# A change to a kernel

A Trainium2 kernel in raw Bass. Each change is traced through the code before it is run; then its result is given, and at the end why.

## The kernel

This version passes the check below. Parts that the changes do not touch are left out, as marked.

~~~python
from contextlib import ExitStack
import concourse.bass as bass
from concourse import mybir
F32 = mybir.dt.float32
F32R = mybir.dt.float32r
ALU = mybir.AluOpType
ACT = mybir.ActivationFunctionType
P = 128
D = 128
BLOCK = 512
TILES = BLOCK // P
PER_CHUNK = 2
RAW_RING = 8
RING = 4
LAG = 3
LAYERS = 3
BRANCHES = 2
LN_EPS = 1e-5
LN_STEPS = 10
FIRST_PASS = {"mlp": (0, 1, 2), "merge": 3, "turn": 6, "aux": 7, "pair": lambda n: 8 + n // 3}
SECOND_PASS = {"mlp": (0, 2, 4), "merge": 6, "turn": 9, "aux": 10, "pair": lambda n: 11 + n * 3 // 4}
def plan(steps):
    by_chunk = {}
    for chunk, step in steps:
        by_chunk.setdefault(chunk, []).append(step)
    return by_chunk
def two_layer_graph_kernel(nc, x, adj_t, x2, square_w, small_w, basis_w, row_w, pair_w, out):
    N = x.shape[0]
    NODE_TILES = N // P
    BLOCKS = N // BLOCK
    CHUNKS = NODE_TILES // PER_CHUNK
    K = basis_w.shape[0]
    QK = BLOCK // D
    QUARTERS = K // QK
    BANKS = TILES * QUARTERS
    AUX = D + K
    PAIRS = BLOCKS // 2
    MERGE = BRANCHES * LAYERS * D
    SUM_STEPS = QUARTERS + 1
    LATE = CHUNKS - BLOCK // P // PER_CHUNK
    opening = ([(0, c) for c in range(LATE)] + [(1, c) for c in range(LATE - 2)]
               + [(0, c) for c in range(LATE, CHUNKS)] + [(1, c) for c in range(LATE - 2, CHUNKS)])
    END_OF_0 = opening.index((0, CHUNKS - 1))
    x_tiles = x.rearrange("(t p) d -> p t d", p=P)
    x2_tiles = x2.rearrange("(t p) d -> p t d", p=P)
    out_tiles = out.rearrange("(b t p) d -> b p t d", p=P, t=TILES)
    x0_dram = nc.dram_tensor("x0_kept", (P, NODE_TILES, D), F32, kind="Internal").ap()
    node_b_dram = nc.dram_tensor("node_b_kept", (P, NODE_TILES, D), F32, kind="Internal").ap()
    def tiles_of(g):
        return slice(g * TILES, (g + 1) * TILES)
    with ExitStack() as ctx:
        def sb(name, shape, dt=F32, within=ctx):
            return within.enter_context(nc.sbuf_tensor(name, shape, dt))
        def sem(name):
            return ctx.enter_context(nc.semaphore(name))
# ... lines 56 to 58 left out
        h_hi = sb("h_hi", [P, NODE_TILES, D], F32R)
        h_lo = sb("h_lo", [P, NODE_TILES, D], F32R)
# ... lines 61 to 70 left out
        rows = sb("rows", [P, D + BRANCHES])
# ... lines 72 to 76 left out
        x0_new = sb("x0_new", [P, TILES, D])
        normed = sb("normed", [P, TILES, D])
        node_b_new = sb("node_b_new", [P, TILES, D])
        h2t_hi = sb("h2t_hi", [P, BLOCK], F32R)
        h2t_lo = sb("h2t_lo", [P, BLOCK], F32R)
        node = sb("node", [P, TILES, K])
        prod = sb("prod", [P, QUARTERS, QK, D])
        psums = sb("psums", [P, QK, D])
        halves = sb("halves", [P, TILES, 6])
        stat = sb("stat", [P, 9, TILES])
        var, std, rstd, newton, shift, mean_sum, mean_gap, squares, spare = (stat[:, n, :] for n in range(9))
        with ExitStack() as first_pass:
            x2_hi = sb("x2_hi", [P, NODE_TILES, D], F32R, first_pass)
            x2_lo = sb("x2_lo", [P, NODE_TILES, D], F32R, first_pass)
        x0 = sb("x0", [P, NODE_TILES, D])
        node_b = sb("node_b", [P, NODE_TILES, D])
        biased_y = node_b_new
        out_buf = [x0_new, normed]
        x2_raw = prod[:].rearrange("p q k f -> p q (k f)")
        bank = [ctx.enter_context(nc.psum_tensor(f"bank{n}", [P, BLOCK], F32)) for n in range(8)]
        acc_h, acc_x2 = bank[0], bank[1]
# ... lines 98 to 100 left out
        merged, turned = bank[4], bank[5]
# ... lines 102 to 104 left out
        lo_ready = sem("lo_ready")
        chunk_used = sem("chunk_used")
        x_in = [sem(f"x_in{g}") for g in range(BLOCKS)]
# ... lines 108 to 114 left out
        ln_step = sem("ln_step")
        ln_root = sem("ln_root")
        normed_ready = sem("normed_ready")
        h_hi_ready = sem("h_hi_ready")
        h_lo_ready = sem("h_lo_ready")
        bm_added = sem("bm_added")
        x2_hi_ready = sem("x2_hi_ready")
        x2_lo_ready = sem("x2_lo_ready")
# ... lines 123 to 139 left out
        h2t_hi_ready = sem("h2t_hi_ready")
        h2t_lo_ready = sem("h2t_lo_ready")
# ... lines 142 to 154 left out
        out_stored = [sem(f"out_stored{n}") for n in range(2)]
        block = ctx.enter_context(nc.Block())
        @block.sync
        def _(sp):
            def load_chunk(sequence, source, c):
                slot = c % RAW_RING
                sp.dma_start(adj_raw[:, slot, :], adj_t[source, c]).then_inc(raw_full[slot], 16)
            def slot_free(blk, c):
                sp.wait_ge(lo_ready, blk * CHUNKS + c - RAW_RING + 1)
            def load_x(g):
                sp.dma_start(y[:, tiles_of(g), :], x_tiles[:, tiles_of(g), :]).then_inc(x_in[g], 16)
            def load_x2(g):
                if g >= QUARTERS:
                    sp.wait_ge(x2_lo_ready, g - QUARTERS + 1)
                slot = g % QUARTERS
                sp.dma_start(x2_raw[:, slot, :].rearrange("p (t d) -> p t d", t=TILES),
                             x2_tiles[:, tiles_of(g), :]).then_inc(x2_in[slot], 16)
            for g in range(BLOCKS):
                load_x(g)
# ... lines 174 to 193 left out
            def load_kept(part, tiles):
                sp.dma_start(x0[:, tiles, :], x0_dram[:, tiles, :]).then_inc(kept_in[part], 16)
                sp.dma_start(node_b[:, tiles, :], node_b_dram[:, tiles, :]).then_inc(kept_in[part], 16)
            LAST = BLOCKS - 1
            for at, (b, c) in enumerate(opening):
                slot_free(BLOCKS, at)
                sp.dma_start(adj_raw[:, at % RAW_RING, :], adj_t[b, c]).then_inc(raw_full[at % RAW_RING], 16)
                if at == RAW_RING + RING:
                    sp.wait_ge(chunk_used, BLOCKS * CHUNKS)
                    sp.wait_ge(x0_stored, 16 * LAST)
                    sp.wait_ge(node_b_stored, 16 * LAST)
                    load_kept(0, slice(0, LAST * TILES))
                if at == 2 * CHUNKS - 4:
                    sp.wait_ge(x0_stored, 16 * BLOCKS)
                    sp.wait_ge(node_b_stored, 16 * BLOCKS)
                    load_kept(1, tiles_of(LAST))
            def store(b, parity):
                sp.wait_ge(out_ready, b + 2)
                sp.dma_start(out_tiles[b], out_buf[parity][:]).then_inc(out_stored[parity], 16)
            def second_pass_block(b, parity):
                for c in range(CHUNKS):
                    slot_free(b + BLOCKS, c)
                    load_chunk(b + BLOCKS, b, c)
                    if c == CHUNKS - 1:
                        store(b - 1, 1 - parity)
# ... lines 219 to 224 left out
            for parity in range(2):
                sp.wait_ge(out_stored[parity], 16 * (PAIRS + 1))
        @block.gpsimd
        def _(pool):
            nc.gpsimd.memset(ln_eps[:], LN_EPS).then_inc(consts, 1)
            nc.gpsimd.memset(ident[:], 0.0).then_inc(consts, 1)
            pool.wait_ge(consts, 2)
            nc.gpsimd.affine_select(out=ident[:], in_=ident[:], compare_op=ALU.not_equal, fill=1.0, base=0,
                                    pattern=[[-1, P]], channel_multiplier=1).then_inc(consts, 1)
            def add_bm(g):
                pool.wait_ge(normed_ready, g + 1)
                bm = rows[:, 0:D].rearrange("p (o d) -> p o d", o=1).to_broadcast([P, TILES, D])
                nc.gpsimd.tensor_tensor(y[:, tiles_of(g), :], y[:, tiles_of(g), :], bm, ALU.add).then_inc(bm_added, 1)
            for g in range(BLOCKS):
                pool.wait_ge(x2_hi_ready, g + 1)
                slot = x2_raw[:, g % QUARTERS, :].rearrange("p (t d) -> p t d", t=TILES)
                nc.gpsimd.tensor_tensor(x2_lo[:, tiles_of(g), :], slot, x2_hi[:, tiles_of(g), :].bitcast(F32),
                                        ALU.subtract).then_inc(x2_lo_ready, 1)
                if g == 0:
                    pool.dma_start(act_f32[:].rearrange("p b n -> p (b n)"), square_w).then_inc(square_in, 16)
# ... lines 245 to 254 left out
            for n in range(QUARTERS):
                cols = slice(n * BLOCK, (n + 1) * BLOCK)
                pool.wait_ge(pair_hi_ready, n + 1)
                nc.gpsimd.tensor_tensor(pair_lo[:, cols], prod[:, n, :, :].rearrange("p k f -> p (k f)"),
                                        pair_hi[:, cols].bitcast(F32), ALU.subtract).then_inc(pair_lo_ready, 1)
            nc.gpsimd.memset(psums[:, 0, 0:1], 0.0).then_inc(sum_step, SUM_STEPS)
            def keep(b):
                pool.wait_ge(x0_ready, b + 1)
                pool.wait_ge(node_ready, b * 2 + 2)
                t = bass.ds(b * TILES, TILES)
                pool.dma_start(x0_dram[:, t, :], x0_new[:]).then_inc(x0_stored, 16)
                pool.dma_start(node_b_dram[:, t, :], node_b_new[:]).then_inc(node_b_stored, 16)
            def sum_tile(b, j):
# ... lines 268 to 270 left out
                pool.wait_ge(sum_step, steps)
                nc.gpsimd.tensor_tensor(psums[:], prod[:, 0], prod[:, 1], ALU.add).then_inc(sum_step, 1)
                for q in range(2, QUARTERS):
                    pool.wait_ge(prod_done, banks + q + 1)
                    pool.wait_ge(sum_step, steps + q - 1)
                    nc.gpsimd.tensor_tensor(psums[:], psums[:], prod[:, q], ALU.add).then_inc(sum_step, 1)
                pool.wait_ge(sum_step, steps + QUARTERS - 1)
                nc.gpsimd.tensor_tensor(psums[:, 0:2], psums[:, 0:2], psums[:, 2:4], ALU.add).then_inc(sum_step, 1)
                pool.wait_ge(sum_step, steps + QUARTERS)
                nc.gpsimd.tensor_tensor(y[:, bass.ds(b * TILES + j, 1), :], psums[:, 0:1], psums[:, 1:2],
                                        ALU.add).then_inc(sum_step, 1)
            with pool.Fori(0, BLOCKS) as b:
                keep(b)
# ... lines 284 to 289 left out
        def _(sc):
            def adj_hi_part(blk, c, held=True):
                rounds = CHUNKS // RAW_RING
                sc.wait_ge(raw_full[c % RAW_RING], (blk * rounds + c // RAW_RING + 1) * 16)
                if held:
                    sc.wait_ge(chunk_used, blk * CHUNKS + c - RING + 1)
                nc.scalar.activation(adj_hi[:, c % RING, :], adj_raw[:, c % RAW_RING, :], ACT.Copy).then_inc(hi_ready, 1)
            def root(g):
                sc.wait_ge(ln_step, g * LN_STEPS + 5)
                nc.scalar.activation(std, var, ACT.Sqrt).then_inc(ln_root, 1)
            def normalize(g, group):
                sc.wait_ge(ln_step, (g + 1) * LN_STEPS)
                for j in range(TILES):
                    done = nc.scalar.activation(normed[:, j, :], group[:, j, :], ACT.Relu,
                                                scale=rstd[:, j:j + 1], bias=shift[:, j:j + 1])
                done.then_inc(normed_ready, 1)
            def take_act(source, br, func, **affine):
                nc.scalar.activation(act_f32[:, br, :], source, func, **affine).then_inc(act_f32_ready[br], 1)
                nc.scalar.activation(act_hi[:, br, :], source, func, **affine).then_inc(act_hi_ready[br], 1)
            def take_acc(b, br):
                if br == 0:
                    sc.wait_ge(acc_h_done, b + 1)
                else:
                    sc.wait_ge(chunk_used, (b + 1) * CHUNKS)
                take_act((acc_h, acc_x2)[br][:], br, ACT.Copy, scale=rows[:, D + br:D + br + 1])
            def mlp_relu(b, layer):
                for br in range(BRANCHES):
                    sc.wait_ge(mlp_done[br], b * LAYERS + layer + 1)
                    at = K + br * LAYERS + layer
                    take_act(mlp_acc[br][:], br, ACT.Relu, bias=small[:, at:at + 1])
            def take_turned(b):
                sc.wait_ge(turn_done, b + 1)
                nc.scalar.activation(h2t_hi[:], turned[:], ACT.Copy).then_inc(h2t_hi_ready, 1)
            def take_aux(b):
                sc.wait_ge(sum_step, (b * TILES + 1) * SUM_STEPS)
                for half in range(2):
                    got = mlp_acc[half][:, 0:2 * AUX].rearrange("p (t c) -> p t c", t=2)
                    t = slice(2 * half, 2 * half + 2)
                    sc.wait_ge(aux_done, b * 2 + half + 1)
                    nc.scalar.activation(node_b_new[:, t, :], got[:, :, 0:D], ACT.Copy)
                    nc.scalar.activation(node[:, t, :], got[:, :, D:AUX], ACT.Copy).then_inc(node_ready, 1)
            def node_work(b, at):
                return plan([(LAG - 1, lambda: take_acc(b, 0)), (LAG - 1, lambda: take_acc(b, 1))]
                            + [(LAG + at["mlp"][n], lambda n=n: mlp_relu(b, n)) for n in range(LAYERS)]
                            + [(LAG + at["merge"], lambda: root(b + BLOCKS)),
                               (LAG + at["merge"] + 1, lambda: normalize(b + BLOCKS, x0_new[:])),
                               (LAG + at["turn"], lambda: take_turned(b)),
                               (LAG + at["aux"], lambda: take_aux(b))])
            sc.wait_ge(consts, 3)
            nc.scalar.activation(spare[:, 0:1], ln_eps[:], ACT.Sqrt)
            def first_part(g):
                sc.wait_ge(x2_in[g % QUARTERS], (g // QUARTERS + 1) * 16)
                nc.scalar.activation(x2_hi[:, tiles_of(g), :],
                                     x2_raw[:, g % QUARTERS, :].rearrange("p (t d) -> p t d", t=TILES),
                                     ACT.Copy).then_inc(x2_hi_ready, 1)
                root(g)
                if g > 0:
                    sc.wait_ge(h_lo_ready, g)
                normalize(g, y[:, tiles_of(g), :])
                sc.wait_ge(normed_ready, g + 1)
                nc.scalar.activation(h_hi[:, tiles_of(g), :], normed[:], ACT.Copy).then_inc(h_hi_ready, 1)
            first_part(0)
            for c in range(CHUNKS):
                adj_hi_part(0, c, held=c >= RING)
                if c % 2 == 1 and c // 2 + 1 < BLOCKS:
                    first_part(c // 2 + 1)
                if c == 8:
                    sc.wait_ge(square_in, 16)
                    nc.scalar.activation(square_hi[:], act_f32[:].rearrange("p b n -> p (b n)"),
                                         ACT.Copy).then_inc(square_hi_ready, 1)
                if c == 10:
                    sc.wait_ge(small_in, 16)
                    nc.scalar.activation(aux_hi[:, D:AUX], small[:, 0:K], ACT.Copy).then_inc(aux_hi_ready, 1)
                    sc.wait_ge(w1b_done, 1)
                    nc.scalar.activation(aux_hi[:, 0:D], bank[2][:, 0:D], ACT.Copy).then_inc(aux_hi_ready, 1)
            sc.wait_ge(scale_ready, 1)
            sc.wait_ge(square_lo_ready, 1)
            def pair_hi_part():
                sc.wait_ge(pair_in, 16)
                for n in range(QUARTERS):
                    nc.scalar.activation(pair_hi[:, n * BLOCK:(n + 1) * BLOCK],
                                         prod[:, n, :, :].rearrange("p k f -> p (k f)"),
                                         ACT.Copy).then_inc(pair_hi_ready, 1)
            pair_hi_part()
            with sc.Fori(0, BLOCKS - 1) as b:
# ... lines 375 to 379 left out
            def y_hi_part(g):
                sc.wait_ge(sum_step, (g * TILES + TILES + 1) * SUM_STEPS)
                sc.wait_ge(chunk_used, BLOCKS * CHUNKS)
                nc.scalar.activation(y_hi[:, tiles_of(g), :], y[:, tiles_of(g), :], ACT.Copy).then_inc(y_hi_ready, 1)
            def take_accy(b, parity, chunks):
                sc.wait_ge(chunk_used, chunks)
                nc.scalar.activation(act_f32[:, parity, :], acc_y[parity][:], ACT.Copy).then_inc(accy_out, 1)
            work = node_work(BLOCKS - 1, SECOND_PASS)
            for at in range(2 * CHUNKS):
# ... lines 389 to 395 left out
                if at == 2 * CHUNKS - 1:
                    take_accy(0, 0, BLOCKS * CHUNKS + END_OF_0 + 1)
            def second_pass_block(b, parity):
                for c in range(CHUNKS):
                    adj_hi_part(b + BLOCKS, c)
                    if c == LAG - 1:
                        take_accy(b - 1, 1 - parity, (b + BLOCKS) * CHUNKS)
# ... lines 403 to 407 left out
        def _(ve):
            def adj_lo_part(blk, c, held=True):
                ve.wait_ge(hi_ready, blk * CHUNKS + c + 1)
                if held:
                    ve.wait_ge(chunk_used, blk * CHUNKS + c - RING + 1)
                nc.vector.tensor_tensor(adj_lo[:, c % RING, :], adj_raw[:, c % RAW_RING, :],
                                        adj_hi[:, c % RING, :].bitcast(F32), ALU.subtract).then_inc(lo_ready, 1)
            def row_moments(g, group):
                at = g * LN_STEPS
                for j in range(TILES):
                    done = nc.vector.bn_stats(halves[:, j, :], group[:, j, :])
                done.then_inc(ln_step, 1)
                ve.wait_ge(ln_step, at + 1)
                nc.vector.tensor_tensor(mean_sum, halves[:, :, 1], halves[:, :, 4], ALU.add)
                nc.vector.tensor_tensor(mean_gap, halves[:, :, 1], halves[:, :, 4], ALU.subtract)
                nc.vector.tensor_tensor(squares, halves[:, :, 2], halves[:, :, 5], ALU.add).then_inc(ln_step, 1)
                ve.wait_ge(ln_step, at + 2)
                nc.vector.scalar_tensor_tensor(mean_gap, mean_gap, 0.25, mean_gap, ALU.mult,
                                               ALU.mult).then_inc(ln_step, 1)
                ve.wait_ge(ln_step, at + 3)
                nc.vector.scalar_tensor_tensor(squares, squares, 1.0 / D, mean_gap, ALU.mult,
                                               ALU.add).then_inc(ln_step, 1)
                ve.wait_ge(ln_step, at + 4)
                nc.vector.tensor_scalar(var, squares, LN_EPS, None, ALU.add).then_inc(ln_step, 1)
            def row_scale(g):
                at = g * LN_STEPS + 5
                ve.wait_ge(ln_root, g + 1)
                nc.vector.reciprocal(rstd, std).then_inc(ln_step, 1)
                ve.wait_ge(ln_step, at + 1)
                nc.vector.tensor_tensor(newton, rstd, rstd, ALU.mult).then_inc(ln_step, 1)
                ve.wait_ge(ln_step, at + 2)
                nc.vector.scalar_tensor_tensor(newton, newton, -0.5, var, ALU.mult, ALU.mult).then_inc(ln_step, 1)
                ve.wait_ge(ln_step, at + 3)
                nc.vector.scalar_tensor_tensor(rstd, newton, 1.5, rstd, ALU.add, ALU.mult).then_inc(ln_step, 1)
                ve.wait_ge(ln_step, at + 4)
                nc.vector.scalar_tensor_tensor(shift, mean_sum, -0.5, rstd, ALU.mult,
                                               ALU.mult).then_inc(ln_step, 1)
            def act_lo_part(b, n):
                for br in range(BRANCHES):
                    ve.wait_ge(act_f32_ready[br], b * (LAYERS + 1) + n + 1)
                    ve.wait_ge(act_hi_ready[br], b * (LAYERS + 1) + n + 1)
                    nc.vector.tensor_tensor(act_lo[:, br, :], act_f32[:, br, :], act_hi[:, br, :].bitcast(F32),
                                            ALU.subtract).then_inc(act_lo_ready[br], 1)
            def add_residual(b):
                ve.wait_ge(merge_done, b + 1)
                ve.wait_ge(sum_step, (b * TILES + 1) * SUM_STEPS)
                nc.vector.tensor_tensor(x0_new[:], merged[:].rearrange("p (t d) -> p t d", t=TILES),
                                        y[:, bass.ds(b * TILES, TILES), :], ALU.add).then_inc(x0_ready, 1)
                ve.wait_ge(x0_ready, b + 1)
                row_moments(b + BLOCKS, x0_new[:])
            def h2t_lo_part(b):
                ve.wait_ge(h2t_hi_ready, b + 1)
                nc.vector.tensor_tensor(h2t_lo[:], turned[:], h2t_hi[:].bitcast(F32),
                                        ALU.subtract).then_inc(h2t_lo_ready, 1)
            def weigh(b, n):
                j, q = n // QUARTERS, n % QUARTERS
                ve.wait_ge(pair_done, b * BANKS + n + 1)
                ve.wait_ge(node_ready, b * 2 + j // 2 + 1)
                ve.wait_ge(sum_step, (b * TILES + j) * SUM_STEPS + max(q, 1))
                coef = node[:, j, q * QK:(q + 1) * QK].rearrange("p (k o) -> p k o", o=1).to_broadcast([P, QK, D])
                nc.vector.tensor_tensor(prod[:, q], pair_acc[q][:].rearrange("p (k f) -> p k f", k=QK), coef,
                                        ALU.mult).then_inc(prod_done, 1)
            def node_work(b, at, end):
                return plan([(LAG, lambda: act_lo_part(b, 0))]
                            + [(LAG + at["mlp"][n], lambda n=n: act_lo_part(b, n + 1)) for n in range(LAYERS)]
                            + [(LAG + at["merge"], lambda: add_residual(b)),
                               (LAG + at["merge"] + 1, lambda: row_scale(b + BLOCKS)),
                               (LAG + at["turn"], lambda: h2t_lo_part(b))]
                            + [(min(LAG + at["pair"](n), end), lambda n=n: weigh(b, n)) for n in range(BANKS)])
            nc.vector.memset(spare[:, 1:2], 0.0).then_inc(prod_done, 1)
            nc.vector.memset(spare[:, 2:3], 0.0).then_inc(out_ready, 1)
            for parity in range(2):
                nc.vector.memset(shift[:, parity:parity + 1], 0.0).then_inc(out_stored[parity], 16)
            def first_part(g):
                ve.wait_ge(x_in[g], 16)
                row_moments(g, y[:, tiles_of(g), :])
                row_scale(g)
                ve.wait_ge(h_hi_ready, g + 1)
                nc.vector.tensor_tensor(h_lo[:, tiles_of(g), :], normed[:], h_hi[:, tiles_of(g), :].bitcast(F32),
                                        ALU.subtract).then_inc(h_lo_ready, 1)
            first_part(0)
            for c in range(CHUNKS):
                adj_lo_part(0, c, held=c >= RING)
                if c % 2 == 1 and c // 2 + 1 < BLOCKS:
                    first_part(c // 2 + 1)
            ve.wait_ge(rows_in, 16)
            nc.vector.tensor_scalar(rows[:, D:D + BRANCHES], rows[:, D:D + BRANCHES], 2.0, None,
                                    ALU.add).then_inc(scale_ready, 1)
            ve.wait_ge(square_hi_ready, 1)
            nc.vector.tensor_tensor(square_lo[:], act_f32[:].rearrange("p b n -> p (b n)"),
                                    square_hi[:].bitcast(F32), ALU.subtract).then_inc(square_lo_ready, 1)
            ve.wait_ge(aux_hi_ready, 2)
            nc.vector.tensor_tensor(aux_lo[:, D:AUX], small[:, 0:K], aux_hi[:, D:AUX].bitcast(F32), ALU.subtract)
            nc.vector.tensor_tensor(aux_lo[:, 0:D], bank[2][:, 0:D], aux_hi[:, 0:D].bitcast(F32),
                                    ALU.subtract).then_inc(aux_lo_ready, 1)
            ve.wait_ge(bm_added, BLOCKS)
            with ve.Fori(0, BLOCKS - 1) as b:
# ... lines 505 to 509 left out
            def y_lo_part(g):
                ve.wait_ge(y_hi_ready, g + 1)
                nc.vector.tensor_tensor(y_lo[:, tiles_of(g), :], y[:, tiles_of(g), :],
                                        y_hi[:, tiles_of(g), :].bitcast(F32), ALU.subtract).then_inc(y_lo_ready, 1)
            def finish(b, parity):
                t = bass.ds(b * TILES, TILES)
                ve.wait_ge(back_done, b + 1)
                nc.vector.tensor_tensor(biased_y[:], out_acc[parity][:].rearrange("p (t d) -> p t d", t=TILES),
                                        node_b[:, t, :], ALU.add).then_inc(biased, 1)
                ve.wait_ge(biased, b + 1)
                ve.wait_ge(out_stored[parity], (b - parity) * 8 + 16)
                nc.vector.scalar_tensor_tensor(out_buf[parity][:], biased_y[:], 0.0, x0[:, t, :], ALU.max,
                                               ALU.add).then_inc(out_ready, 1)
            work = node_work(BLOCKS - 1, SECOND_PASS, 2 * CHUNKS - 1)
            for at in range(2 * CHUNKS):
# ... lines 525 to 533 left out
            finish(0, 0)
            def second_pass_block(b, parity):
                for c in range(CHUNKS):
                    adj_lo_part(b + BLOCKS, c)
                    if c == LAG + 2:
                        finish(b - 1, 1 - parity)
# ... lines 540 to 544 left out
        def _(pe):
            def exact(acc, hi, lo, right_hi, right_lo, start, stop):
                nc.tensor.matmul(acc, hi, right_hi, start=start, stop=False)
                nc.tensor.matmul(acc, hi, right_lo, start=False, stop=False)
                return nc.tensor.matmul(acc, lo, right_hi, start=False, stop=stop)
            def times_adj(acc, hi, lo, c, slot):
                for n in range(PER_CHUNK):
                    k = c * PER_CHUNK + n
                    cols = slice(n * BLOCK, (n + 1) * BLOCK)
                    done = exact(acc[:], hi[:, k, :], lo[:, k, :], adj_hi[:, slot, cols], adj_lo[:, slot, cols],
                                 start=(k == 0), stop=(k == NODE_TILES - 1))
                return done
            def first_pass_chunk(blk, c, before=None):
                pe.wait_ge(lo_ready, blk * CHUNKS + c + 1)
                if c == 0 and before is not None:
                    pe.wait_ge(act_hi_ready[0], before * (LAYERS + 1) + 1)
                done = times_adj(acc_h, h_hi, h_lo, c, c % RING)
                if c == CHUNKS - 1:
                    done.then_inc(acc_h_done, 1)
                if c == 0 and before is not None:
                    pe.wait_ge(act_hi_ready[1], before * (LAYERS + 1) + 1)
                times_adj(acc_x2, x2_hi, x2_lo, c, c % RING).then_inc(chunk_used, 1)
            def mlp_layer(b, layer):
                for br in range(BRANCHES):
                    w = slice((br * LAYERS + layer) * D, (br * LAYERS + layer + 1) * D)
                    pe.wait_ge(act_lo_ready[br], b * (LAYERS + 1) + layer + 1)
                    exact(mlp_acc[br][:], square_hi[:, w], square_lo[:, w], act_hi[:, br, :], act_lo[:, br, :],
                          start=True, stop=True).then_inc(mlp_done[br], 1)
            def merge(b):
                for br in range(BRANCHES):
                    pe.wait_ge(act_lo_ready[br], (b + 1) * (LAYERS + 1))
                pe.wait_ge(prod_done, b * BANKS + 1)
                for j in range(TILES):
                    cols = slice(j * P, (j + 1) * P)
                    for br in range(BRANCHES):
                        w = slice(MERGE + br * D, MERGE + (br + 1) * D)
                        done = exact(merged[:, cols], act_hi[:, br, cols], act_lo[:, br, cols], square_hi[:, w],
                                     square_lo[:, w], start=(br == 0), stop=(br == BRANCHES - 1))
                done.then_inc(merge_done, 1)
            def turn(b):
                pe.wait_ge(normed_ready, b + BLOCKS + 1)
                for j in range(TILES):
                    done = nc.tensor.transpose(turned[:, j * P:(j + 1) * P], normed[:, j, :], ident[:])
                done.then_inc(turn_done, 1)
            def aux(b):
                pe.wait_ge(h2t_lo_ready, b + 1)
                for j in range(TILES):
                    at = (j % 2) * AUX
                    cols = slice(j * P, (j + 1) * P)
                    done = exact(mlp_acc[j // 2][:, at:at + AUX], h2t_hi[:, cols], h2t_lo[:, cols], aux_hi[:],
                                 aux_lo[:], start=True, stop=True)
                    if j % 2 == 1:
                        done.then_inc(aux_done, 1)
            def pair_bank(b, n):
                j, q = n // QUARTERS, n % QUARTERS
                cols, part = slice(j * P, (j + 1) * P), slice(q * BLOCK, (q + 1) * BLOCK)
                if n >= QUARTERS:
                    pe.wait_ge(prod_done, b * BANKS + n - QUARTERS + 2)
                exact(pair_acc[q][:], h2t_hi[:, cols], h2t_lo[:, cols], pair_hi[:, part], pair_lo[:, part],
                      start=True, stop=True).then_inc(pair_done, 1)
            def node_work(b, at):
                return plan([(at["mlp"][n], lambda n=n: mlp_layer(b, n)) for n in range(LAYERS)]
                            + [(at["merge"], lambda: merge(b)),
                               (at["turn"], lambda: turn(b)),
                               (at["aux"], lambda: aux(b))]
                            + [(at["pair"](n), lambda n=n: pair_bank(b, n)) for n in range(BANKS)])
            for c in range(CHUNKS):
                if c % 2 == 0:
                    pe.wait_ge(h_lo_ready, c // 2 + 1)
                    pe.wait_ge(x2_lo_ready, c // 2 + 1)
                first_pass_chunk(0, c)
                if c == 4:
                    pe.wait_ge(basis_in, 16)
                    nc.tensor.matmul(bank[2][:, 0:D], basis[:, D:D + P], basis[:, 0:D], start=True,
                                     stop=True).then_inc(w1b_done, 1)
            pe.wait_ge(square_lo_ready, 1)
            pe.wait_ge(aux_lo_ready, 1)
            with pe.Fori(0, BLOCKS - 1) as b:
                work = node_work(b, FIRST_PASS)
                for c in range(CHUNKS):
                    first_pass_chunk(b + 1, c, before=b)
                    if c == FIRST_PASS["pair"](0):
                        pe.wait_ge(pair_lo_ready, QUARTERS)
                    for step in work.get(c, []):
                        step()
            def second_pass_chunk(parity, c, at, used):
                pe.wait_ge(lo_ready, used + 1)
                times_adj(acc_y[parity], y_hi, y_lo, c, at % RING).then_inc(chunk_used, 1)
            def turn_back(b, parity):
                pe.wait_ge(accy_out, b + 1)
                pe.wait_ge(out_ready, b - parity + 1)
                for j in range(TILES):
                    cols = slice(j * P, (j + 1) * P)
                    done = nc.tensor.transpose(out_acc[parity][:, cols], act_f32[:, parity, cols], ident[:])
                done.then_inc(back_done, 1)
            work = node_work(BLOCKS - 1, SECOND_PASS)
            for at, (b, c) in enumerate(opening):
                if c % 2 == 0:
                    pe.wait_ge(y_lo_ready, c // 2 + 1)
                if c == 0:
                    pe.wait_ge(act_hi_ready[b], (BLOCKS - 1) * (LAYERS + 1) + 1)
                second_pass_chunk(b, c, at, BLOCKS * CHUNKS + at)
                for step in work.get(at, []):
                    step()
            turn_back(0, 0)
            def second_pass_block(b, parity):
                for c in range(CHUNKS):
                    second_pass_chunk(parity, c, c, (b + BLOCKS) * CHUNKS + c)
                    if c == 1:
                        turn_back(b - 1, 1 - parity)
# ... lines 655 to 658 left out
def kernel(**inputs):
# ... lines 660 to 662 left out
    def plain(a):
        return np.ascontiguousarray(a)
# ... lines 665 to 685 left out
    args = [nc.dram_tensor(name, a.shape, mybir.dt.from_np(a.dtype), kind="ExternalInput").ap()
            for name, a in arrays.items()]
    out = nc.dram_tensor("out", (n, D), F32, kind="ExternalOutput").ap()
# ... lines 689 to 692 left out
~~~

## The check

Each version is built for the chip and then run in the instruction-level simulator with its race detector on. The run must end, and the outputs must be finite and agree with the reference within bounds. A version can fail by a data race, a semaphore race, a deadlock, NaN or inf, wrong values, a read of memory that it has not written, or a refusal by the build. The simulator fills memory that was never written with NaN and refuses most reads of bytes that still belong to an earlier tile.

## Change 1, to the kernel above

~~~diff
--- before.py
+++ after.py
@@ -16,8 +16,8 @@
 LAYERS = 3
 BRANCHES = 2
 LN_EPS = 1e-5
-LN_STEPS = 10
-FIRST_PASS = {"mlp": (0, 1, 2), "merge": 3, "turn": 6, "aux": 7, "pair": lambda n: 8 + n // 3}
+LN_STEPS = 9
+FIRST_PASS = {"mlp": (1, 2, 3), "merge": 5, "turn": 8, "aux": 10, "pair": lambda n: 11 + n // 4}
 SECOND_PASS = {"mlp": (0, 2, 4), "merge": 6, "turn": 9, "aux": 10, "pair": lambda n: 11 + n * 3 // 4}
 def plan(steps):
     by_chunk = {}
@@ -46,6 +46,10 @@
     out_tiles = out.rearrange("(b t p) d -> b p t d", p=P, t=TILES)
     x0_dram = nc.dram_tensor("x0_kept", (P, NODE_TILES, D), F32, kind="Internal").ap()
     node_b_dram = nc.dram_tensor("node_b_kept", (P, NODE_TILES, D), F32, kind="Internal").ap()
+    BATCHES = (range(0, 1), range(1, 4), range(4, BLOCKS))
+    BATCH_OF = [n for n, groups in enumerate(BATCHES) for _ in groups]
+    def batch_tiles(n):
+        return slice(BATCHES[n][0] * TILES, (BATCHES[n][-1] + 1) * TILES)
     def tiles_of(g):
         return slice(g * TILES, (g + 1) * TILES)
     with ExitStack() as ctx:
@@ -82,9 +86,9 @@
         node = sb("node", [P, TILES, K])
         prod = sb("prod", [P, QUARTERS, QK, D])
         psums = sb("psums", [P, QK, D])
-        halves = sb("halves", [P, TILES, 6])
-        stat = sb("stat", [P, 9, TILES])
-        var, std, rstd, newton, shift, mean_sum, mean_gap, squares, spare = (stat[:, n, :] for n in range(9))
+        halves = sb("halves", [P, NODE_TILES, 6])
+        stat = sb("stat", [P, 8, NODE_TILES])
+        var, std, rstd, newton, mean, mean_gap, squares, spare = (stat[:, n, :] for n in range(8))
         with ExitStack() as first_pass:
             x2_hi = sb("x2_hi", [P, NODE_TILES, D], F32R, first_pass)
             x2_lo = sb("x2_lo", [P, NODE_TILES, D], F32R, first_pass)
@@ -294,15 +298,9 @@
                 if held:
                     sc.wait_ge(chunk_used, blk * CHUNKS + c - RING + 1)
                 nc.scalar.activation(adj_hi[:, c % RING, :], adj_raw[:, c % RAW_RING, :], ACT.Copy).then_inc(hi_ready, 1)
-            def root(g):
-                sc.wait_ge(ln_step, g * LN_STEPS + 5)
-                nc.scalar.activation(std, var, ACT.Sqrt).then_inc(ln_root, 1)
-            def normalize(g, group):
-                sc.wait_ge(ln_step, (g + 1) * LN_STEPS)
-                for j in range(TILES):
-                    done = nc.scalar.activation(normed[:, j, :], group[:, j, :], ACT.Relu,
-                                                scale=rstd[:, j:j + 1], bias=shift[:, j:j + 1])
-                done.then_inc(normed_ready, 1)
+            def root(n, tiles=slice(0, TILES)):
+                sc.wait_ge(ln_step, n * LN_STEPS + 5)
+                nc.scalar.activation(std[:, tiles], var[:, tiles], ACT.Sqrt).then_inc(ln_root, 1)
             def take_act(source, br, func, **affine):
                 nc.scalar.activation(act_f32[:, br, :], source, func, **affine).then_inc(act_f32_ready[br], 1)
                 nc.scalar.activation(act_hi[:, br, :], source, func, **affine).then_inc(act_hi_ready[br], 1)
@@ -319,7 +317,7 @@
                     take_act(mlp_acc[br][:], br, ACT.Relu, bias=small[:, at:at + 1])
             def take_turned(b):
                 sc.wait_ge(turn_done, b + 1)
-                nc.scalar.activation(h2t_hi[:], turned[:], ACT.Copy).then_inc(h2t_hi_ready, 1)
+                nc.scalar.activation(h2t_hi[:], turned[:], ACT.Relu).then_inc(h2t_hi_ready, 1)
             def take_aux(b):
                 sc.wait_ge(sum_step, (b * TILES + 1) * SUM_STEPS)
                 for half in range(2):
@@ -331,28 +329,35 @@
             def node_work(b, at):
                 return plan([(LAG - 1, lambda: take_acc(b, 0)), (LAG - 1, lambda: take_acc(b, 1))]
                             + [(LAG + at["mlp"][n], lambda n=n: mlp_relu(b, n)) for n in range(LAYERS)]
-                            + [(LAG + at["merge"], lambda: root(b + BLOCKS)),
-                               (LAG + at["merge"] + 1, lambda: normalize(b + BLOCKS, x0_new[:])),
+                            + [(LAG + at["merge"], lambda: root(b + len(BATCHES))),
                                (LAG + at["turn"], lambda: take_turned(b)),
                                (LAG + at["aux"], lambda: take_aux(b))])
             sc.wait_ge(consts, 3)
             nc.scalar.activation(spare[:, 0:1], ln_eps[:], ACT.Sqrt)
-            def first_part(g):
+            def x2_hi_part(g):
                 sc.wait_ge(x2_in[g % QUARTERS], (g // QUARTERS + 1) * 16)
                 nc.scalar.activation(x2_hi[:, tiles_of(g), :],
                                      x2_raw[:, g % QUARTERS, :].rearrange("p (t d) -> p t d", t=TILES),
                                      ACT.Copy).then_inc(x2_hi_ready, 1)
-                root(g)
-                if g > 0:
-                    sc.wait_ge(h_lo_ready, g)
-                normalize(g, y[:, tiles_of(g), :])
+            def h_hi_part(g):
                 sc.wait_ge(normed_ready, g + 1)
-                nc.scalar.activation(h_hi[:, tiles_of(g), :], normed[:], ACT.Copy).then_inc(h_hi_ready, 1)
-            first_part(0)
+                nc.scalar.activation(h_hi[:, tiles_of(g), :], normed[:], ACT.Relu).then_inc(h_hi_ready, 1)
+            x2_hi_part(0)
+            root(0, batch_tiles(0))
             for c in range(CHUNKS):
+                g = c // 2
                 adj_hi_part(0, c, held=c >= RING)
-                if c % 2 == 1 and c // 2 + 1 < BLOCKS:
-                    first_part(c // 2 + 1)
+                if c == 0:
+                    h_hi_part(0)
+                if c == 1:
+                    root(1, batch_tiles(1))
+                if c == 5:
+                    root(2, batch_tiles(2))
+                if g + 1 < BLOCKS:
+                    if c % 2 == 0:
+                        x2_hi_part(g + 1)
+                    else:
+                        h_hi_part(g + 1)
                 if c == 8:
                     sc.wait_ge(square_in, 16)
                     nc.scalar.activation(square_hi[:], act_f32[:].rearrange("p b n -> p (b n)"),
@@ -412,36 +417,44 @@
                     ve.wait_ge(chunk_used, blk * CHUNKS + c - RING + 1)
                 nc.vector.tensor_tensor(adj_lo[:, c % RING, :], adj_raw[:, c % RAW_RING, :],
                                         adj_hi[:, c % RING, :].bitcast(F32), ALU.subtract).then_inc(lo_ready, 1)
-            def row_moments(g, group):
-                at = g * LN_STEPS
-                for j in range(TILES):
-                    done = nc.vector.bn_stats(halves[:, j, :], group[:, j, :])
+            def row_stats(n, rows, tiles):
+                at = n * LN_STEPS
+                for j in range(tiles.start, tiles.stop):
+                    done = nc.vector.bn_stats(halves[:, j, :], rows[:, j, :])
                 done.then_inc(ln_step, 1)
                 ve.wait_ge(ln_step, at + 1)
-                nc.vector.tensor_tensor(mean_sum, halves[:, :, 1], halves[:, :, 4], ALU.add)
-                nc.vector.tensor_tensor(mean_gap, halves[:, :, 1], halves[:, :, 4], ALU.subtract)
-                nc.vector.tensor_tensor(squares, halves[:, :, 2], halves[:, :, 5], ALU.add).then_inc(ln_step, 1)
+                halves_t = halves[:, tiles, :]
+                nc.vector.tensor_tensor(mean[:, tiles], halves_t[:, :, 1], halves_t[:, :, 4], ALU.add)
+                nc.vector.tensor_tensor(mean_gap[:, tiles], halves_t[:, :, 1], halves_t[:, :, 4], ALU.subtract)
+                nc.vector.tensor_tensor(squares[:, tiles], halves_t[:, :, 2], halves_t[:, :, 5],
+                                        ALU.add).then_inc(ln_step, 1)
                 ve.wait_ge(ln_step, at + 2)
-                nc.vector.scalar_tensor_tensor(mean_gap, mean_gap, 0.25, mean_gap, ALU.mult,
-                                               ALU.mult).then_inc(ln_step, 1)
+                nc.vector.tensor_scalar(mean[:, tiles], mean[:, tiles], 0.5, None, ALU.mult)
+                nc.vector.scalar_tensor_tensor(mean_gap[:, tiles], mean_gap[:, tiles], 0.25, mean_gap[:, tiles],
+                                               ALU.mult, ALU.mult).then_inc(ln_step, 1)
                 ve.wait_ge(ln_step, at + 3)
-                nc.vector.scalar_tensor_tensor(squares, squares, 1.0 / D, mean_gap, ALU.mult,
-                                               ALU.add).then_inc(ln_step, 1)
+                nc.vector.scalar_tensor_tensor(squares[:, tiles], squares[:, tiles], 1.0 / D, mean_gap[:, tiles],
+                                               ALU.mult, ALU.add).then_inc(ln_step, 1)
                 ve.wait_ge(ln_step, at + 4)
-                nc.vector.tensor_scalar(var, squares, LN_EPS, None, ALU.add).then_inc(ln_step, 1)
-            def row_scale(g):
-                at = g * LN_STEPS + 5
-                ve.wait_ge(ln_root, g + 1)
-                nc.vector.reciprocal(rstd, std).then_inc(ln_step, 1)
+                nc.vector.tensor_scalar(var[:, tiles], squares[:, tiles], LN_EPS, None, ALU.add).then_inc(ln_step, 1)
+            def row_scale(n, tiles):
+                at = n * LN_STEPS + 5
+                r, t = rstd[:, tiles], newton[:, tiles]
+                ve.wait_ge(ln_root, n + 1)
+                nc.vector.reciprocal(r, std[:, tiles]).then_inc(ln_step, 1)
                 ve.wait_ge(ln_step, at + 1)
-                nc.vector.tensor_tensor(newton, rstd, rstd, ALU.mult).then_inc(ln_step, 1)
+                nc.vector.tensor_tensor(t, r, r, ALU.mult).then_inc(ln_step, 1)
                 ve.wait_ge(ln_step, at + 2)
-                nc.vector.scalar_tensor_tensor(newton, newton, -0.5, var, ALU.mult, ALU.mult).then_inc(ln_step, 1)
+                nc.vector.scalar_tensor_tensor(t, t, -0.5, var[:, tiles], ALU.mult, ALU.mult).then_inc(ln_step, 1)
                 ve.wait_ge(ln_step, at + 3)
-                nc.vector.scalar_tensor_tensor(rstd, newton, 1.5, rstd, ALU.add, ALU.mult).then_inc(ln_step, 1)
+                nc.vector.scalar_tensor_tensor(r, t, 1.5, r, ALU.add, ALU.mult).then_inc(ln_step, 1)
                 ve.wait_ge(ln_step, at + 4)
-                nc.vector.scalar_tensor_tensor(shift, mean_sum, -0.5, rstd, ALU.mult,
-                                               ALU.mult).then_inc(ln_step, 1)
+            def normalize(rows, tiles):
+                for j in range(TILES):
+                    col = slice(tiles.start + j, tiles.start + j + 1)
+                    done = nc.vector.tensor_scalar(normed[:, j, :], rows[:, tiles.start + j, :], mean[:, col],
+                                                   rstd[:, col], ALU.subtract, ALU.mult)
+                done.then_inc(normed_ready, 1)
             def act_lo_part(b, n):
                 for br in range(BRANCHES):
                     ve.wait_ge(act_f32_ready[br], b * (LAYERS + 1) + n + 1)
@@ -454,11 +467,14 @@
                 nc.vector.tensor_tensor(x0_new[:], merged[:].rearrange("p (t d) -> p t d", t=TILES),
                                         y[:, bass.ds(b * TILES, TILES), :], ALU.add).then_inc(x0_ready, 1)
                 ve.wait_ge(x0_ready, b + 1)
-                row_moments(b + BLOCKS, x0_new[:])
+                row_stats(b + len(BATCHES), x0_new[:], slice(0, TILES))
+            def scale_x0(b):
+                row_scale(b + len(BATCHES), slice(0, TILES))
+                normalize(x0_new[:], slice(0, TILES))
             def h2t_lo_part(b):
                 ve.wait_ge(h2t_hi_ready, b + 1)
-                nc.vector.tensor_tensor(h2t_lo[:], turned[:], h2t_hi[:].bitcast(F32),
-                                        ALU.subtract).then_inc(h2t_lo_ready, 1)
+                nc.vector.scalar_tensor_tensor(h2t_lo[:], turned[:], 0.0, h2t_hi[:].bitcast(F32), ALU.max,
+                                               ALU.subtract).then_inc(h2t_lo_ready, 1)
             def weigh(b, n):
                 j, q = n // QUARTERS, n % QUARTERS
                 ve.wait_ge(pair_done, b * BANKS + n + 1)
@@ -471,25 +487,42 @@
                 return plan([(LAG, lambda: act_lo_part(b, 0))]
                             + [(LAG + at["mlp"][n], lambda n=n: act_lo_part(b, n + 1)) for n in range(LAYERS)]
                             + [(LAG + at["merge"], lambda: add_residual(b)),
-                               (LAG + at["merge"] + 1, lambda: row_scale(b + BLOCKS)),
+                               (LAG + at["merge"] + 1, lambda: scale_x0(b)),
                                (LAG + at["turn"], lambda: h2t_lo_part(b))]
                             + [(min(LAG + at["pair"](n), end), lambda n=n: weigh(b, n)) for n in range(BANKS)])
             nc.vector.memset(spare[:, 1:2], 0.0).then_inc(prod_done, 1)
             nc.vector.memset(spare[:, 2:3], 0.0).then_inc(out_ready, 1)
             for parity in range(2):
-                nc.vector.memset(shift[:, parity:parity + 1], 0.0).then_inc(out_stored[parity], 16)
-            def first_part(g):
-                ve.wait_ge(x_in[g], 16)
-                row_moments(g, y[:, tiles_of(g), :])
-                row_scale(g)
+                nc.vector.memset(spare[:, 3 + parity:4 + parity], 0.0).then_inc(out_stored[parity], 16)
+            def x_stats(n):
+                for g in BATCHES[n]:
+                    ve.wait_ge(x_in[g], 16)
+                row_stats(n, y[:], batch_tiles(n))
+            def h_lo_part(g):
                 ve.wait_ge(h_hi_ready, g + 1)
-                nc.vector.tensor_tensor(h_lo[:, tiles_of(g), :], normed[:], h_hi[:, tiles_of(g), :].bitcast(F32),
-                                        ALU.subtract).then_inc(h_lo_ready, 1)
-            first_part(0)
+                nc.vector.scalar_tensor_tensor(h_lo[:, tiles_of(g), :], normed[:], 0.0,
+                                               h_hi[:, tiles_of(g), :].bitcast(F32), ALU.max,
+                                               ALU.subtract).then_inc(h_lo_ready, 1)
+            x_stats(0)
+            row_scale(0, batch_tiles(0))
+            normalize(y[:], tiles_of(0))
             for c in range(CHUNKS):
+                g = c // 2
                 adj_lo_part(0, c, held=c >= RING)
-                if c % 2 == 1 and c // 2 + 1 < BLOCKS:
-                    first_part(c // 2 + 1)
+                if c == 0:
+                    h_lo_part(0)
+                    x_stats(1)
+                if c == 1:
+                    row_scale(1, batch_tiles(1))
+                if c == 4:
+                    x_stats(2)
+                if c == 5:
+                    row_scale(2, batch_tiles(2))
+                if c % 2 == 0 and g > 0:
+                    h_lo_part(g)
+                if c % 2 == 1 and g + 1 < BLOCKS:
+                    ve.wait_ge(h_lo_ready, g + 1)
+                    normalize(y[:], tiles_of(g + 1))
             ve.wait_ge(rows_in, 16)
             nc.vector.tensor_scalar(rows[:, D:D + BRANCHES], rows[:, D:D + BRANCHES], 2.0, None,
                                     ALU.add).then_inc(scale_ready, 1)
@@ -564,6 +597,12 @@
                 if c == 0 and before is not None:
                     pe.wait_ge(act_hi_ready[1], before * (LAYERS + 1) + 1)
                 times_adj(acc_x2, x2_hi, x2_lo, c, c % RING).then_inc(chunk_used, 1)
+            def first_chunk_of_all():
+                pe.wait_ge(lo_ready, 1)
+                pe.wait_ge(x2_lo_ready, 1)
+                times_adj(acc_x2, x2_hi, x2_lo, 0, 0)
+                pe.wait_ge(h_lo_ready, 1)
+                times_adj(acc_h, h_hi, h_lo, 0, 0).then_inc(chunk_used, 1)
             def mlp_layer(b, layer):
                 for br in range(BRANCHES):
                     w = slice((br * LAYERS + layer) * D, (br * LAYERS + layer + 1) * D)
@@ -608,7 +647,8 @@
                                (at["turn"], lambda: turn(b)),
                                (at["aux"], lambda: aux(b))]
                             + [(at["pair"](n), lambda n=n: pair_bank(b, n)) for n in range(BANKS)])
-            for c in range(CHUNKS):
+            first_chunk_of_all()
+            for c in range(1, CHUNKS):
                 if c % 2 == 0:
                     pe.wait_ge(h_lo_ready, c // 2 + 1)
                     pe.wait_ge(x2_lo_ready, c // 2 + 1)
~~~

### Trace

1. The hunks in order.
   - Constants: `LN_STEPS` 10→9, and a later `FIRST_PASS` schedule.
   - `BATCHES`, `batch_tiles`; `BATCH_OF` is unused in the print.
   - `halves` and `stat` widen to `NODE_TILES`. `mean_sum` and `shift` go, `mean` comes.
   - ACT: `root` takes tiles, `normalize` is removed, `take_turned` and `h_hi` use Relu, and `first_part` splits.
   - DVE: `row_stats`, `row_scale`, `normalize`, `scale_x0`, `x_stats` and `h_lo_part`; the `h2t_lo` and `h_lo` formulas change; the memsets move to `spare`.
   - PE: `first_chunk_of_all`.

2. Sizes. `QUARTERS = K // 4`, and four pair banks fit beside banks 0–3 when K=16, so BANKS=16. N=4096 gives BLOCKS 8, CHUNKS 16, NODE_TILES 32. Lines that would fix these are left out; the code (`c == 10`, `psums[:, 2:4]`) agrees with them.

3. Space. Bytes per partition, with unseen shapes inferred from use:
   - adj_raw 32768, adj_hi/lo 32768, h_hi/lo 32768, y 16384, x2 pair or x0+node_b 32768: 147456.
   - square 8192, pair 16384, x0_new/normed/node_b_new 6144, h2t 4096, node 256, prod 8192, psums 2048, act 12288: 205056.
   - rows 520, aux 1152, basis 1024, ident 512, small about 88, ln_eps 4: 208356.
   - `halves` is now 32·6·4=768 and `stat` 8·32·4=1024, against 96+144 before. The total is 210148.

   The Trainium skill gives about 208 KiB usable. That leaves about 2,700 bytes, taking y_hi/y_lo to share h_hi/h_lo, since separate ones would not have fitted before. It fits, on inferred shapes.

4. Is the `ln_step` count right? `row_stats` increments on the last bn_stats, the first squares, mean_gap, the second squares and var: 5. `row_scale` increments on reciprocal, newton twice and rstd: 4. The sum is 9.
   - Batch 0 runs 0→9, batch 1 9→18, batch 2 18→27, and block b starts at (b+3)·9.
   - ACT `root` waits for 5, 14, 23, then (b+3)·9+5. `row_scale` waits `ln_root` n+1. Roots are issued in the order 0, 1, 2, 3…
   - `row_scale` ends with `ve.wait_ge(ln_step, at + 4)`, which is n·9+9, so rstd has landed before `normalize` reads it. `mean` is halved ahead of the mean_gap operation whose increment is awaited at at+3. The first write of `mean` carries no increment, but the later squares operation does, and it is awaited at at+2.

5. Does the first-pass startup stall?
   - ACT: x2_hi(0), root(0) waits 5. DVE: x_stats(0) reaches 5, row_scale(0), normalize(0) gives normed_ready 1.
   - c=0: ACT adj_hi(0), h_hi(0), x2_hi(1). DVE adj_lo(0), h_lo(0) waits h_hi_ready 1, x_stats(1) reaches 14. PE does acc_x2, waits h_lo_ready 1, does acc_h.
   - c=1: ACT root(1) waits 14, then h_hi(1) waits normed_ready 2. DVE row_scale(1), then `ve.wait_ge(h_lo_ready, 1)`, normalize(1).
   - c=4: DVE's held wait is chunk_used 1, which the first chunk gives; x_stats(2) covers tiles 16–31. c=5: root(2) waits 23, row_scale(2), normalize(3).
   - c=13: normalize(7); c=14: h_lo(7) for PE chunk 14. DVE at 14 needs only chunk_used 11.

   Every wait has an earlier producer. x2_hi(g+1) moved one chunk earlier; SP's load order is partly left out, and a raw ring of 8 leaves room.

6. Are the `normed` hazards covered now that DVE writes it? normalize(g+1) follows h_lo_part(g), which waits `h_hi_ready, g + 1`, so ACT's read has ended, and DVE waits its own h_lo_ready. In blocks, PE's turn(b-1) reads it; add_residual(b) waits merge_done b+1, and merge(b) comes after that turn on PE, where matmuls complete in program order. Closed.

7. Is `y` read after add_bm alters it? Pool waits normed_ready g+1, raised after x_stats of that batch and normalize(g). x_stats(2) covers only groups 4–7, which are not normalised by then. No overlap.

8. Is the ReLU moved consistently? normed is now unclipped. Its consumers are h_hi (Relu), h_lo (`ALU.max` 0 minus h_hi) and the transpose; then h2t_hi uses Relu and h2t_lo max 0. ReLU commutes with transpose. `(x-mean)*rstd` uses mean = half the sum of the half means, matching the old shift. h2t_lo has one PSUM input and one SBUF input, which is within the Trainium skill's limit of one PSUM tensor input. Two pointer scalars are both F32.

9. Column reuse: row_stats for blocks writes columns 0–3 of halves/var/mean, after batch 0's uses on DVE; ACT's read of var[0:4] ended before ln_root, which DVE awaited. Memsets write `spare` columns 1–4, apart from ACT's column 0. Eight names match the eight planes.

10. Does the new first-pass schedule deadlock? Adj work at chunk c needs chunk_used c-3 in the block.
    - mlp: PE after chunk 1 needs DVE act_lo at 3 (chunk_used 0). ACT relu comes at 4, 5, 6; act_lo n=3 at DVE 6 (needs 3) feeds merge after chunk 5.
    - add_residual at DVE 8 (needs 5, PE has given 6); root at ACT 8; scale_x0 at DVE 9 (needs 6); turn after PE chunk 8. take_turned and h2t_lo at 11 (needs 8, PE has given 9).
    - aux after PE chunk 10 waits h2t_lo. take_aux at ACT 13 needs 10, and 11 are given.
    - pair n=0–3 after chunk 11. n=4–7 after 12 wait weigh 0–3, at DVE 14, which needs chunk_used 11. n=8–11 after 13 wait weigh 4–7 at DVE 15 (17 or more is clamped; the `end` argument is left out, but the old 16 already needed a clamp), needing 13-1=12. n=12–15 after 14 wait weigh 8–11, also at DVE 15.

    All satisfiable with the ring of 4.

11. PSUM banks under the new times: merge waits `prod_done, b * BANKS + 1`, so earlier weighs have finished. pair_bank follows aux, which waits h2t_lo_ready; DVE's h2t_lo itself waits h2t_hi_ready, so both readers of `turned` are done. merged was read before normed_ready, which turn awaits. aux reuses mlp_acc after merge's act_lo waits. No pair of engines is left unordered.

12. first_chunk_of_all: start comes at k=0 in separate banks; chunk_used rides on the last acc_h matmul and so covers acc_x2 too. A single increment keeps the count 1 at the end of chunk 0.

13. Second pass: `mlp` unchanged; root at 9, scale_x0 at 10, turn on PE after 9. DVE 10 needs seven chunks of the ten given. finish writes normed only for parity 1, long after the last turn.

14. No fault was found in the printed lines. The riskiest new access is DVE rewriting `normed` while ACT reads it for h_hi, closed by `ve.wait_ge(h_hi_ready, g + 1)`. Remaining doubt rests on the roughly 2.7 KB space margin and omitted lines. A pass is forecast.

Verdict before the run: it passes the check (chance of passing: 87 in 100).

### Result

The version passed the check.

## Why change 1 passed

A near version failed with a data race:

~~~text
RaceCondition: Single-core race (core 0)
WRITE(normed) without proper synchronization with prior op READ(normed) which is DVE instruction #55, but this WRITE is only synchronized with DVE instructions through #53.
Prior Instruction I-1527 : DVE TensorScalarPtr wait:S[h_hi_ready]>=2 out=[dt.float32r@h_lo_set+512:[[4096, 128], [1, 512]]] in=[dt.float32@normed_set:[[512, 128], [1, 512]], 0, dt.float32@h_hi_set+512:[[4096, 128], [1, 512]]] op0=AluOpType.max reverse0=False op1=AluOpType.subtract reverse1=False apply_transpose=False is_tensor_scalar_addr=False is_scalar_tensor_tensor=True is_tensor_tensor_scan=False negate_second_output=False  update:S[h_lo_ready]++1
[cut]
~~~

From that version to this one:

~~~diff
--- before.py
+++ after.py
@@ -519,9 +519,9 @@
                 if c == 5:
                     row_scale(2, batch_tiles(2))
-                if g + 1 < BLOCKS:
-                    if c % 2 == 1:
-                        normalize(y[:], tiles_of(g + 1))
-                    elif g > 0:
-                        h_lo_part(g)
+                if c % 2 == 0 and g > 0:
+                    h_lo_part(g)
+                if c % 2 == 1 and g + 1 < BLOCKS:
+                    ve.wait_ge(h_lo_ready, g + 1)
+                    normalize(y[:], tiles_of(g + 1))
             ve.wait_ge(rows_in, 16)
             nc.vector.tensor_scalar(rows[:, D:D + BRANCHES], rows[:, D:D + BRANCHES], 2.0, None,
~~~

The place that could most easily have broken is the single buffer `normed`, now rewritten by DVE. In the loop, `h_lo_part(g)` reads it and `normalize(y[:], tiles_of(g + 1))` overwrites it one chunk later. `ve.wait_ge(h_lo_ready, g + 1)` stands between them, and `h_lo_ready` rises when that read completes.

The near version lacks this wait. It also puts `h_lo_part(g)` under `if g + 1 < BLOCKS:`, so the last group's h_lo is never made and PE's `pe.wait_ge(h_lo_ready, c // 2 + 1)` at chunk 14 would never be met; the repair mends that as well, but the message shown reports only the race. The message names the read as I-1527 (`wait:S[h_hi_ready]>=2`, output at `h_lo_set+512`), which is `h_lo_part(1)` at c=2. The write is likely `normalize` of group 2 at c=3. Before it comes `adj_lo_part(0, 3, held=False)`, which waits on ACT's `hi_ready`; that does not cover DVE #55. At c=1 the `ln_step` waits of `row_scale(1)` follow the read and would have covered it, which fits the race appearing first at group 2.

Before the change ACT wrote `normed`, and `sc.wait_ge(h_lo_ready, g)` protected the read.

The deciding rule comes from the message: program order on DVE does not count as synchronization for a write after a read. The Trainium skill reports a stale same-engine read-after-write on the Vector engine, but does not say this for write-after-read. The near version on a chip: not run.

The trace in hindsight. The forecast was right. Step 6 decided it: it closed DVE's own read with "DVE waits its own h_lo_ready". Step 14 put the risk on ACT's read and `h_hi_ready`, which the near version also had.

Step 10 is false in "17 or more is clamped". `LAG + 11 + n // 4` gives 14, 15, 16, 17, and 16 (n=8–11) also lies past the last chunk, 15; the step's own use of DVE 15 agrees.

Steps 2 and 3 inferred K=16 and the shapes; the message's 4096-element rows confirm 32 node tiles, and the pass shows that the build accepts the space. Step 10 took the clamp's `end` from left-out lines. The pass settles the schedule doubt in the simulator.

To carry over. When the rewriting of a single buffer moves onto the engine that also reads it last, check that the wait on that read's completion moves with it; the checker does not accept DVE program order for it.
